# Reordering the depthwise-convolution channel blocks in the first pass: VectorE tap chains, score accumulation, and the matching TensorE and ScalarE waits

A Trainium2 kernel in raw Bass, reviewed for correctness before it was run.

## The reference

~~~python
import numpy as np
import jax
import jax.numpy as jnp
def _softmax(x, axis=-1):
    return jax.nn.softmax(x, axis=axis)
def _gelu(x):
    return jax.nn.gelu(x, approximate=True)
def _silu(x):
    return jax.nn.silu(x)
def _sigmoid(x):
    return jax.nn.sigmoid(x)
def _layernorm(x, axis=-1, eps=1e-5):
    m = jnp.mean(x, axis=axis, keepdims=True)
    v = jnp.var(x, axis=axis, keepdims=True)
    return (x - m) / jnp.sqrt(v + eps)
def _scatter_add(tgt, idx, src, axis=0):
    return tgt.at[idx].add(src)
def _segment_sum(src, seg, n):
    return jax.ops.segment_sum(src, seg, n)
kernel_name = 'mk_conv_preact_d1_conv_nchw192_9b1ea6'
def setup_inputs(seed: int = 0):
    np.random.seed(seed)
    _w = jnp.asarray
    def _rec_inputs():
        import jax
        import jax.numpy as jnp
        _gk = jax.random.key(seed)
        x = -0.0002221 + 1 * jax.random.normal(jax.random.fold_in(_gk, 1), (2, 192, 256, 256), jnp.float32)
        return x
    x = _rec_inputs()
    def _L0_conv_setup():
        import jax, jax.numpy as jnp
        import numpy as np
        DIM = 192
        HEADS = 8
        EPS = 1e-12
        def _l2norm(t):
            n = jnp.sqrt(jnp.sum(t * t, axis=-1, keepdims=True))
            return t / jnp.maximum(n, EPS)
        key = jax.random.key(seed)
        k1, k2, k3, k4 = jax.random.split(key, 4)
        b, c, h, w = (2, DIM, 256, 256)
        x = jax.random.normal(k1, (b, c, h, w), dtype=jnp.float32)
        qkv_w = jax.random.normal(k2, (3 * c, c), dtype=jnp.float32) * (1.0 / np.sqrt(c))
        dw_w = jax.random.normal(k3, (3 * c, 1, 3, 3), dtype=jnp.float32) * (1.0 / 3.0)
        proj_w = jax.random.normal(k4, (c, c), dtype=jnp.float32) * (1.0 / np.sqrt(c))
        temperature = jnp.ones((HEADS, 1, 1), dtype=jnp.float32)
        return {'x': x, 'qkv_w': qkv_w, 'dw_w': dw_w, 'proj_w': proj_w, 'temperature': temperature}
    _L0_conv_all = _L0_conv_setup()
    _L0_conv_in = {k: v for k, v in _L0_conv_all.items() if k in ('qkv_w', 'dw_w', 'proj_w', 'temperature', )}
    del _L0_conv_all
    return {
        "x": x,
        "L0_conv_qkv_w": _L0_conv_in["qkv_w"],
        "L0_conv_dw_w": _L0_conv_in["dw_w"],
        "L0_conv_proj_w": _L0_conv_in["proj_w"],
        "L0_conv_temperature": _L0_conv_in["temperature"],
    }
def reference(x, L0_conv_qkv_w, L0_conv_dw_w, L0_conv_proj_w, L0_conv_temperature):
    import jax
    import jax.numpy as jnp
    def _L0_conv_ref(x, qkv_w, dw_w, proj_w, temperature):
        import jax, jax.numpy as jnp
        import numpy as np
        DIM = 192
        HEADS = 8
        EPS = 1e-12
        def _l2norm(t):
            n = jnp.sqrt(jnp.sum(t * t, axis=-1, keepdims=True))
            return t / jnp.maximum(n, EPS)
        b, c, h, w = x.shape
        qkv = jnp.einsum('oc,bchw->bohw', qkv_w, x)
        qkv = jax.lax.conv_general_dilated(qkv, dw_w, window_strides=(1, 1), padding='SAME', feature_group_count=3 * c, dimension_numbers=('NCHW', 'OIHW', 'NCHW'))
        q, k, v = jnp.split(qkv, 3, axis=1)
        q = q.reshape(b, HEADS, c, -1)
        k = k.reshape(b, HEADS, c, -1)
        v = v.reshape(b, HEADS, c, -1)
        q = _l2norm(q)
        k = _l2norm(k)
        attn = jnp.einsum('bhcn,bhdn->bhcd', q, k) * temperature
        attn = jax.nn.softmax(attn, axis=-1)
        out = jnp.einsum('bhcd,bhdn->bhcn', attn, v)
        out = out.reshape(b, c, h, w)
        out = jnp.einsum('oc,bchw->bohw', proj_w, out)
        return out
    def _gn(v, G=32, eps=1e-5):
        B_, C_, H_, W_ = v.shape
        g = v.reshape(B_, G, C_ // G, H_, W_)
        m = jnp.mean(g, axis=(2, 3, 4), keepdims=True)
        s = jnp.var(g, axis=(2, 3, 4), keepdims=True)
        return ((g - m) / jnp.sqrt(s + eps)).reshape(v.shape)
    def _ln_c(v, eps=1e-6):
        m = jnp.mean(v, axis=1, keepdims=True)
        s = jnp.var(v, axis=1, keepdims=True)
        return (v - m) / jnp.sqrt(s + eps)
    def _ln_t(v, eps=1e-5):
        m = jnp.mean(v, axis=-1, keepdims=True)
        s = jnp.var(v, axis=-1, keepdims=True)
        return (v - m) / jnp.sqrt(s + eps)
    def _to_tokens(v):
        B_, C_, H_, W_ = v.shape
        return v.reshape(B_, C_, H_ * W_).transpose(0, 2, 1)
    def _from_tokens(t, like):
        B_, C_, H_, W_ = like.shape
        return t.transpose(0, 2, 1).reshape(B_, C_, H_, W_)
    x = x + _L0_conv_ref(_gn(x), L0_conv_qkv_w, L0_conv_dw_w, L0_conv_proj_w, L0_conv_temperature)
    return x
_drawn_inputs = setup_inputs
def setup_inputs(seed=0):
    import zlib
    import numpy as np
    out = dict(_drawn_inputs(seed))
    spreads = {'L0_conv_temperature': (1.0, 0.2)}
    factors = {}
    for name, (base, spread) in spreads.items():
        noise = np.random.default_rng([zlib.crc32(name.encode()), seed]).standard_normal(out[name].shape)
        drawn = base * np.exp(spread * noise) if base else spread * noise
        out[name] = jnp.asarray(drawn.astype(out[name].dtype))
    for name, factor in factors.items():
        out[name] = (out[name] * factor).astype(out[name].dtype)
    return out
~~~

## The kernel before

This version passed the check below.

~~~python
from contextlib import ExitStack
import concourse.bass as bass
from concourse import mybir
ALU = mybir.AluOpType
ACT = mybir.ActivationFunctionType
F32 = mybir.dt.float32
AX_X = mybir.AxisListType.X
P = 128
BATCH, C, H, W = 2, 192, 256, 256
HEADS, HC = 8, 24
CHUNKS = 8
RPC = H // CHUNKS
HALF = CHUNKS // 2
REST = C - P
L = HC * CHUNKS
LP = L // 2
SETS, STEPS = RPC + 2, RPC
PAD = W + 2
GROUPS = 32
GN_EPS, NORM_EPS = 1e-5, 1e-12
GN_CHUNK = 4096
GN_CHUNKS = C * H * W // P // GN_CHUNK
BN = 512
PE_CHUNKS = 6
ORDER = (0, 2, 1)
PLACE = (0, 2, 1)
PE_FILLS = PE_CHUNKS // 2
FILLS = PE_FILLS + 12
TAPS = [(dy, dx) for dy in range(3) for dx in range(3)]
BANK = 512
DMA = 16
CONSTS = 12
def conv_preact_kernel(nc, x, w_qkv_t, dw, proj_t, temperature, ident_in, group_avg_in, group_sel_in, out):
    inv_norms = nc.dram_tensor("inv_norms", [2 * C, CHUNKS], F32).ap()
    v_rows = nc.dram_tensor("v_rows", [2, C, CHUNKS, W], F32).ap()
    x_sets = x.rearrange("b c (s r) w -> b c s r w", s=CHUNKS)
    out_sets = out.rearrange("b c (s r) w -> b c s r w", s=CHUNKS)
    x_flat = x.rearrange("b c h w -> b (c h w)").rearrange("b (p k n) -> b p k n", p=P, n=GN_CHUNK)
    with ExitStack() as ctx:
        nc.disable_value_cache = True
        ctx.enter_context(nc.allow_non_contiguous_dma("norms of a few KB are permuted"))
        def sb(name, shape, dt=F32):
            return ctx.enter_context(nc.sbuf_tensor(name, shape, dt))
        def sem(name):
            return ctx.enter_context(nc.semaphore(name))
        w_main = sb("w_main", [P, 3 * C])
        w_rest = sb("w_rest", [P, 3 * C])
        taps = sb("taps", [P, 5, 9])
        proj_main = sb("proj_main", [P, C])
        proj_rest_mem = sb("proj_rest", [P, C])
        proj_rest = proj_rest_mem[REST:P, :]
        ident = sb("ident", [P, P])
        group_avg = sb("group_avg", [P, P])
        group_sel = sb("group_sel", [P, 2, P])
        temp = sb("temp", [LP, HEADS])
        zeros = sb("zeros", [P, W])
        gn = sb("gn", [P, 16])
        gn_scale = sb("gn_scale", [P, 2])
        gn_bias = sb("gn_bias", [P, 2])
        sumsq = sb("sumsq", [P, 3, CHUNKS])
        sq_step = sb("sq_step", [P, 2, 3, CHUNKS])
        nrm = sb("nrm", [P, 4, 3, CHUNKS])
        row_scale = sb("row_scale", [LP, HEADS, 2])
        soft = sb("soft", [LP, 4, HEADS, 2])
        attn_mem = sb("attn_mem", [P, 2 * HEADS * L])
        diag = sb("diag", [P, 9, P])
        x_ring = sb("x_ring", [P, 2, 12, W])
        scores_mem = sb("scores_mem", [P, HEADS * 2 * L])
        u_mem = sb("u_mem", [P, 4 * 3 * CHUNKS * PAD])
        conv_mem = sb("conv_mem", [P, 3 * CHUNKS * W])
        qk_mem = sb("qk_mem", [P, CHUNKS * 2 * 2 * C])
        attn_t = attn_mem[0:LP, :].rearrange("p (g h n) -> p g h n", g=2, h=HEADS)
        junk = attn_mem[:, 0:CHUNKS * W].rearrange("p (s w) -> p s w", s=CHUNKS)
        gn_in = [conv_mem[:, 0:GN_CHUNK], qk_mem[:, 0:GN_CHUNK]]
        bn = qk_mem[:, GN_CHUNK:GN_CHUNK + GN_CHUNKS * (GN_CHUNK // BN) * 6].rearrange("p (k s) -> p k s", s=6)
        scores = scores_mem[0:LP, :].rearrange("p (h n) -> p h n", h=HEADS)
        u1 = u_mem[:, :].rearrange("p (m q s w) -> p m q s w", m=3, q=4, s=CHUNKS)
        conv1 = conv_mem[:, :].rearrange("p (m s w) -> p m s w", m=3, s=CHUNKS)
        qk_t = qk_mem[:, :].rearrange("p (x c s) -> p x c s", x=2, s=CHUNKS)
        logits = qk_mem[0:LP, 0:HEADS * 2 * L].rearrange("p (h g n) -> p h g n", h=HEADS, g=2)
        k_scale = conv_mem[0:LP, 0:HEADS * L].rearrange("p (h n) -> p h n", h=HEADS)
        t0, t1 = 4 * CHUNKS * PAD, 6 * CHUNKS * PAD
        u2_main = u1[:, 0]
        u2_rest = u_mem[:, t0:t1].rearrange("p (q s w) -> p q s w", q=4, s=HALF)
        o = t1
        resid = u_mem[:, o:o + 2 * 12 * W].rearrange("p (q s w) -> p q s w", q=2, s=12)
        o += 2 * 12 * W
        ao_main = u_mem[:, o:o + CHUNKS * W].rearrange("p (s w) -> p s w", s=CHUNKS)
        o += CHUNKS * W
        ao_rest = u_mem[REST:P, o:o + CHUNKS * W].rearrange("p (s w) -> p s w", s=CHUNKS)
        o += CHUNKS * W
        assert o <= 12 * CHUNKS * PAD
        v_main = conv1[:, 0:2]
        v_rest = qk_mem[:, 0:2 * HALF * W].rearrange("p (q s w) -> p q s w", q=2, s=HALF)
        o = 2 * HALF * W
        v_in = qk_mem[0:LP, o:o + 2 * HEADS * W].rearrange("p (h w) -> p h w", h=2 * HEADS)
        o_t = scores_mem[:, :].rearrange("p (x c s) -> p x c s", x=2, s=CHUNKS)
        psum = ctx.enter_context(nc.psum_tensor("psum", [P, 8, BANK], F32))
        consts_loaded = sem("consts_loaded")
        zeroed = sem("zeroed")
        diag_made = sem("diag_made")
        gn_loaded = [sem("gn_loaded0"), sem("gn_loaded1")]
        gn_read = sem("gn_read")
        gn_dve = sem("gn_dve")
        gn_pe = sem("gn_pe")
        gn_act = sem("gn_act")
        gn_step, soft_step = sem("gn_step"), sem("soft_step")
        sums_zeroed = sem("sums_zeroed")
        x1_loaded = [sem("x1_loaded0"), sem("x1_loaded1")]
        x1_normed = sem("x1_normed")
        u1_ready, u1_evac = sem("u1_ready"), sem("u1_evac")
        mac1, conv1_done = sem("mac1"), sem("conv1_done")
        qkt_ready, qkt_evac = sem("qkt_ready"), sem("qkt_evac")
        squared, sq_added = sem("squared"), sem("sq_added")
        scores_ready, scores_added = sem("scores_ready"), sem("scores_added")
        soft_act, soft_dve, soft_pe, soft_dma = sem("soft_act"), sem("soft_dve"), sem("soft_pe"), sem("soft_dma")
        attn_t_evac = sem("attn_t_evac")
        x2_loaded = [sem("x2_loaded0"), sem("x2_loaded1")]
        x2_normed = sem("x2_normed")
        u2_ready, u2_evac = sem("u2_ready"), sem("u2_evac")
        mac2, conv2_done = sem("mac2"), sem("conv2_done")
        v_stored = [sem("v_stored0"), sem("v_stored1")]
        v_loaded = sem("v_loaded")
        ot_ready, ot_evac = sem("ot_ready"), sem("ot_evac")
        ao_ready, ao_evac = sem("ao_ready"), sem("ao_evac")
        proj_ready, resid_done = sem("proj_ready"), sem("resid_done")
        resid_loaded = [sem("resid_loaded0"), sem("resid_loaded1")]
        out_stored = [sem("out_stored0"), sem("out_stored1")]
        block = ctx.enter_context(nc.Block())
        def walk(eng, body):
            for c in range(2, 6):
                body(0, c)
            with eng.Fori(1, STEPS // 4 - 1) as i:
                for c in range(2, 6):
                    body(i, c)
            for c in range(2, 6):
                body(STEPS // 4 - 1, c)
        def first(i, c, t):
            return isinstance(i, int) and 4 * i + c < t
        def at(i, c):
            return 4 * i + c if isinstance(i, int) else None
        def move(i, c, by):
            return i, c + by
        @block.sync
        def _(sp):
            sp.dma_start(w_main[:, :], w_qkv_t[0:P, :]).then_inc(consts_loaded, DMA)
            for half in range(2):
                rows = slice(REST * half, REST * (half + 1))
                sp.dma_start(w_rest[rows, :], w_qkv_t[P:C, :]).then_inc(consts_loaded, DMA)
                sp.dma_start(taps[rows, 4, :], dw[2 * C + P:3 * C, :]).then_inc(consts_loaded, DMA)
            sp.dma_start(taps[:, 0:4, :], dw[0:4 * P, :].rearrange("(m p) k -> p m k", p=P)).then_inc(consts_loaded, DMA)
            sp.dma_start(proj_main[:, :], proj_t[0:P, :]).then_inc(consts_loaded, DMA)
            sp.dma_start(proj_rest, proj_t[P:C, :]).then_inc(consts_loaded, DMA)
            sp.dma_start(ident[:, :], ident_in[:, :]).then_inc(consts_loaded, DMA)
            sp.dma_start(group_avg[:, :], group_avg_in[:, :]).then_inc(consts_loaded, DMA)
            sp.dma_start(group_sel[:, :, :], group_sel_in[:, :, :]).then_inc(consts_loaded, DMA)
            sp.dma_start(temp[:, :], temperature[:, :].partition_broadcast(LP)).then_inc(consts_loaded, DMA)
            def load_set(b, i, c, loaded):
                t, q = at(i, c), c % 2
                sp.wait_ge(consts_loaded, CONSTS * DMA)
                lo, hi = (1 if t == 0 else 0), (CHUNKS - 1 if t == SETS - 1 else CHUNKS)
                if t == 0:
                    row = lambda c0, c1, s0, s1: x_sets[b, c0:c1, s0 - 1:s1 - 1, RPC - 1, :]
                elif t == SETS - 1:
                    row = lambda c0, c1, s0, s1: x_sets[b, c0:c1, s0 + 1:s1 + 1, 0, :]
                else:
                    row = lambda c0, c1, s0, s1: x_sets[b, c0:c1, s0:s1, 4 * i + c - 1, :]
                sp.dma_start(x_ring[:, q, lo:hi, :], row(0, P, lo, hi)).then_inc(loaded[q], DMA)
                sp.dma_start(x_ring[0:REST, q, 8 + lo:12, :], row(P, C, lo, HALF)).then_inc(loaded[q], DMA)
                sp.dma_start(x_ring[REST:P, q, 8:hi + 4, :], row(P, C, HALF, hi)).then_inc(loaded[q], DMA)
            with sp.Fori(0, BATCH) as b:
                def gn_load(k, q):
                    sp.wait_ge(consts_loaded, CONSTS * DMA)
                    sp.dma_start(gn_in[q], x_flat[b, :, k, :]).then_inc(gn_loaded[q], DMA)
                gn_load(0, 0)
                gn_load(1, 1)
                with sp.Fori(1, GN_CHUNKS // 2) as i:
                    for q in range(2):
                        sp.wait_ge(gn_read, b * GN_CHUNKS + 2 * i + q - 1)
                        gn_load(2 * i + q, q)
                load_set(b, 0, 0, x1_loaded)
                load_set(b, 0, 1, x1_loaded)
                def step1(i, c):
                    sp.wait_ge(u1_ready, 6 * (SETS * b + 4 * i + c - 1))
                    load_set(b, i, c, x1_loaded)
                walk(sp, step1)
                sp.wait_ge(soft_dve, 5 * b + 1)
                sp.dma_start(inv_norms.rearrange("(m p) s -> p m s", p=P), nrm[:, 3]).then_inc(soft_dma, DMA)
                sp.wait_ge(soft_dma, DMA * (3 * b + 1))
                q_norms = inv_norms[0:C, :].rearrange("c s -> (c s)").rearrange("(h g p) -> p h g", g=2, p=LP)
                sp.dma_start(row_scale[:, :, :], q_norms).then_inc(soft_dma, DMA)
                k_norms = inv_norms[C:2 * C, :].rearrange("(o c) s -> o (c s)", o=1)
                sp.dma_start(conv_mem[0:LP, 0:HEADS * L], k_norms.partition_broadcast(LP)).then_inc(soft_dma, DMA)
                def load_resid(i, c):
                    q = c % 2
                    r = 4 * i + c - 2
                    sp.wait_ge(consts_loaded, CONSTS * DMA)
                    sp.dma_start(resid[:, q, 0:8, :], x_sets[b, 0:P, :, r, :]).then_inc(resid_loaded[q], DMA)
                    sp.dma_start(resid[0:REST, q, 8:12, :], x_sets[b, P:C, 0:HALF, r, :]).then_inc(resid_loaded[q], DMA)
                    sp.dma_start(resid[REST:P, q, 8:12, :], x_sets[b, P:C, HALF:CHUNKS, r, :]).then_inc(resid_loaded[q], DMA)
                def store_v(i, c):
                    q = c % 2
                    sp.wait_ge(conv2_done, 2 * (STEPS * b + 4 * i + c - 1))
                    sp.dma_start(v_rows[q, 0:P], v_main[:, q]).then_inc(v_stored[q], DMA)
                    sp.dma_start(v_rows[q, P:C, 0:HALF], v_rest[0:REST, q]).then_inc(v_stored[q], DMA)
                    sp.dma_start(v_rows[q, P:C, HALF:CHUNKS], v_rest[REST:P, q]).then_inc(v_stored[q], DMA)
                def load_v(i, c):
                    q = c % 2
                    sp.wait_ge(v_stored[q], 3 * DMA * (STEPS // 2 * b + 2 * i + (c - 2) // 2 + 1))
                    if not first(i, c, 3):
                        sp.wait_ge(ot_ready, 8 * (STEPS * b + 4 * i + c - 2))
                    sp.dma_start(v_in, v_rows[q].rearrange("c s w -> (c s) w").rearrange("(h p) w -> p h w", p=LP)).then_inc(v_loaded, DMA)
                def store_out(i, c):
                    q, r = c % 2, 4 * i + c - 2
                    sp.wait_ge(resid_done, 6 * (STEPS * b + r + 1))
                    sp.wait_ge(consts_loaded, CONSTS * DMA)
                    sp.dma_start(out_sets[b, 0:P, :, r, :], resid[:, q, 0:8, :]).then_inc(out_stored[q], DMA)
                    sp.dma_start(out_sets[b, P:C, 0:HALF, r, :], resid[0:REST, q, 8:12, :]).then_inc(out_stored[q], DMA)
                    sp.dma_start(out_sets[b, P:C, HALF:CHUNKS, r, :], resid[REST:P, q, 8:12, :]).then_inc(out_stored[q], DMA)
                def load_next(i, c):
                    sp.wait_ge(u2_ready, 6 * (SETS * b + 4 * i + c + 1))
                    load_set(b, *move(i, c, 2), x2_loaded)
                load_set(b, 0, 0, x2_loaded)
                load_set(b, 0, 1, x2_loaded)
                load_resid(0, 2)
                load_resid(0, 3)
                for c in (0, 1):
                    load_next(0, c)
                def step2(i, c):
                    if at(i, c) is None or at(i, c) + 2 < SETS:
                        load_next(i, c)
                    if not first(i, c, 3):
                        store_v(*move(i, c, -1))
                        load_v(*move(i, c, -1))
                    if not first(i, c, 5):
                        j, d = move(i, c, -3)
                        store_out(j, d)
                        sp.wait_ge(out_stored[d % 2], 3 * DMA * (STEPS // 2 * b + 2 * j + (d - 2) // 2 + 1))
                        load_resid(j, d + 2)
                walk(sp, step2)
                last = STEPS // 4 - 1
                store_v(last, 5)
                load_v(last, 5)
                store_out(last, 3)
                sp.wait_ge(out_stored[1], 3 * DMA * (STEPS // 2 * b + 2 * last + 1))
                load_resid(last, 5)
                store_out(last, 4)
                store_out(last, 5)
            for q in range(2):
                sp.wait_ge(out_stored[q], 3 * DMA * STEPS // 2 * BATCH)
        @block.tensor
        def _(pe):
            pe.wait_ge(consts_loaded, CONSTS * DMA)
            def x_tile(q, s, n):
                half, l = s // HALF, s % HALF
                rows = slice(REST * half, REST * (half + 1))
                return x_ring[:, q, s:s + n, :], rows, x_ring[rows, q, 8 + l:8 + l + n, :]
            def first_conv1(b, i, c):
                T = SETS * b + 4 * i + c
                pe.wait_ge(x1_normed, T + 1)
                for m in range(3):
                    for half in range(2):
                        g = 2 * m + half
                        if not (first(i, c, 1) and g < 2):
                            pe.wait_ge(u1_evac, 6 * T + g - 1)
                        for j in range(2):
                            x0, rows, x1 = x_tile(c % 2, HALF * half + 2 * j, 2)
                            bank = psum[:, 2 * half + j, :]
                            pe.matmul(bank, w_main[:, P * m:P * (m + 1)], x0, start=True, stop=False)
                            mm = pe.matmul(bank, w_rest[rows, P * m:P * (m + 1)], x1, start=False, stop=True)
                        mm.then_inc(u1_ready, 1)
            def taps_on_pe(b, i, c):
                n = STEPS * b + 4 * i + c - 2
                for j in range(PE_FILLS):
                    if not (first(i, c, 3) and j < 2):
                        pe.wait_ge(qkt_evac, FILLS * n + j - 1)
                    for k, (dy, dx) in enumerate(TAPS):
                        mm = pe.matmul(psum[:, 4 + (c * FILLS + j) % 2, :], diag[:, k, :],
                                       u1[:, 2, (c + 2 + dy) % 4, 2 * j:2 * j + 2, dx:dx + W], start=k == 0, stop=k == 8)
                    mm.then_inc(qkt_ready, 1)
            def transpose_qk(b, i, c, m):
                n = STEPS * b + 4 * i + c - 2
                pe.wait_ge(conv1_done, 3 * n + PLACE[m] + 1)
                for j in range(4):
                    fill = PE_FILLS + 4 * PLACE[m] + j
                    pe.wait_ge(qkt_evac, FILLS * n + fill - 1)
                    for a in range(4):
                        mm = pe.transpose(psum[:, 4 + (c * FILLS + fill) % 2, P * a:P * (a + 1)],
                                          conv1[:, m, HALF * (j % 2) + a, P * (j // 2):P * (j // 2 + 1)], ident[:, :])
                    mm.then_inc(qkt_ready, 1)
            def head_rows(xh, c0):
                return qk_t[:, xh, c0:c0 + HC, :].rearrange("p j s -> p (j s)")
            def make_scores(b, i, c):
                n = STEPS * b + 4 * i + c - 2
                pe.wait_ge(qkt_evac, FILLS * (n + 1))
                for h in range(HEADS):
                    if not (first(i, c, 3) and h < 2):
                        pe.wait_ge(scores_added, 8 * n + h - 1)
                    for g in range(2):
                        for xh in range(2):
                            mm = pe.matmul(psum[0:LP, 6 + h % 2, L * g:L * (g + 1)],
                                           head_rows(xh, HC * h)[:, LP * g:LP * (g + 1)],
                                           head_rows(xh, C + HC * h), start=xh == 0, stop=xh == 1)
                    mm.then_inc(scores_ready, 1)
            def first_conv2(b, i, c):
                T = SETS * b + 4 * i + c
                pe.wait_ge(x2_normed, T + 1)
                for g in range(6):
                    if not (first(i, c, 1) and g < 2):
                        pe.wait_ge(u2_evac, 6 * T + g - 1)
                    if g < 4:
                        x0, rows, x1 = x_tile(c % 2, 2 * g, 2)
                        bank = psum[:, g % 2, :]
                        pe.matmul(bank, w_main[:, 2 * C:2 * C + P], x0, start=True, stop=False)
                        mm = pe.matmul(bank, w_rest[rows, 2 * C:2 * C + P], x1, start=False, stop=True)
                    else:
                        for half in range(2):
                            x0, rows, x1 = x_tile(c % 2, HALF * half + 2 * (g - 4), 2)
                            bank = psum[REST * half:REST * (half + 1), g % 2, :]
                            pe.matmul(bank, w_main[:, 2 * C + P:3 * C], x0, start=True, stop=False)
                            mm = pe.matmul(bank, w_rest[rows, 2 * C + P:3 * C], x1, start=False, stop=True)
                    mm.then_inc(u2_ready, 1)
            def attend(b, i, c):
                n = STEPS * b + 4 * i + c - 2
                pe.wait_ge(v_loaded, DMA * (n + 1))
                for k in range(8):
                    if not (first(i, c, 3) and k < 2):
                        pe.wait_ge(ot_evac, 8 * n + k - 1)
                    xh, h0 = k // 4, 2 * (k % 4)
                    for h in range(h0, h0 + 2):
                        for g in range(2):
                            mm = pe.matmul(psum[:, 2 + k % 2, L * (h - h0):L * (h - h0 + 1)],
                                           v_in[:, 2 * h + g, P * xh:P * (xh + 1)], attn_t[:, g, h, :], start=g == 0, stop=g == 1)
                    mm.then_inc(ot_ready, 1)
                pe.wait_ge(ot_evac, 8 * (n + 1))
                for k in range(8):
                    if not (first(i, c, 3) and k < 2):
                        pe.wait_ge(ao_evac, 8 * n + k - 1)
                    s, c0, c1 = 2 * (k // 2), REST * (k % 2), P + REST * (k % 2)
                    for a in range(4):
                        mm = pe.transpose(psum[:, 4 + k % 2, P * a:P * (a + 1)],
                                          o_t[:, a % 2, c0:c1, s + a // 2], ident[:, :])
                    mm.then_inc(ao_ready, 1)
            def project(b, i, c):
                n = STEPS * b + 4 * i + c - 2
                pe.wait_ge(ao_evac, 8 * (n + 1))
                for g in range(6):
                    if not (first(i, c, 3) and g < 2):
                        pe.wait_ge(resid_done, 6 * n + g - 1)
                    for half in ([0] if g < 4 else [0, 1]):
                        s = 2 * g if g < 4 else HALF * half + 2 * (g - 4)
                        rows, cols = (slice(0, P), slice(0, P)) if g < 4 else (
                            slice(REST * half, REST * (half + 1)), slice(P, C))
                        bank = psum[rows, 6 + g % 2, :]
                        pe.matmul(bank, proj_main[:, cols], ao_main[:, s:s + 2, :], start=True, stop=False)
                        mm = pe.matmul(bank, proj_rest[:, cols], ao_rest[:, s:s + 2, :], start=False, stop=True)
                    mm.then_inc(proj_ready, 1)
            with pe.Fori(0, BATCH) as b:
                pe.wait_ge(diag_made, 1)
                pe.wait_ge(gn_dve, 5 * b + 1)
                pe.matmul(psum[:, 0, 0:2], group_avg[:, :], gn[:, 0:2], start=True, stop=True).then_inc(gn_pe, 1)
                pe.wait_ge(gn_dve, 5 * b + 2)
                pe.matmul(psum[:, 1, 0:2], group_sel[:, 0, :], gn[:, 4:6], start=True, stop=True)
                pe.matmul(psum[:, 1, 2:4], group_sel[:, 1, :], gn[:, 4:6], start=True, stop=True).then_inc(gn_pe, 1)
                for c in range(3):
                    first_conv1(b, 0, c)
                def step1(i, c):
                    if at(i, c) != SETS - 1:
                        first_conv1(b, *move(i, c, 1))
                    taps_on_pe(b, i, c)
                    for m in ORDER:
                        transpose_qk(b, i, c, m)
                    make_scores(b, i, c)
                walk(pe, step1)
                pe.wait_ge(soft_dve, 5 * b + 5)
                for k in range(8):
                    g, h0 = k // 4, 2 * (k % 4)
                    if k >= 2:
                        pe.wait_ge(attn_t_evac, 8 * b + k - 1)
                    for h in range(h0, h0 + 2):
                        for gq in range(2):
                            mm = pe.transpose(psum[0:LP, 4 + k % 2, L * (h - h0) + LP * gq:L * (h - h0) + LP * (gq + 1)],
                                              logits[:, h, gq, LP * g:LP * (g + 1)], ident[0:LP, 0:LP])
                    mm.then_inc(soft_pe, 1)
                pe.wait_ge(attn_t_evac, 8 * (b + 1))
                for c in range(3):
                    first_conv2(b, 0, c)
                def step2(i, c):
                    if at(i, c) != SETS - 1:
                        first_conv2(b, *move(i, c, 1))
                    if not first(i, c, 4):
                        project(b, *move(i, c, -2))
                    if not first(i, c, 3):
                        attend(b, *move(i, c, -1))
                walk(pe, step2)
                last = STEPS // 4 - 1
                project(b, last, 4)
                attend(b, last, 5)
                project(b, last, 5)
        @block.scalar
        def _(act):
            act.wait_ge(zeroed, 1)
            def normalise(b, i, c, loaded, normed):
                t, q = at(i, c), c % 2
                act.wait_ge(loaded[q], 3 * DMA * (SETS // 2 * b + 2 * i + c // 2 + 1))
                lo, hi = (1 if t == 0 else 0), (CHUNKS - 1 if t == SETS - 1 else CHUNKS)
                def norm(p0, p1, s0, s1, k):
                    part = x_ring[p0:p1, q, s0:s1, :]
                    return act.activation(part, part, ACT.Identity, bias=gn_bias[p0:p1, k:k + 1], scale=gn_scale[p0:p1, k:k + 1])
                norm(0, P, lo, hi, 0)
                if lo == 0 and hi == CHUNKS:
                    norm(0, P, 8, 12, 1).then_inc(normed, 1)
                else:
                    out_main, out_rest, rows = (0, 8, slice(0, REST)) if lo else (CHUNKS - 1, 11, slice(REST, P))
                    norm(0, REST, 8 + lo, 12, 1)
                    norm(REST, P, 8, 4 + hi, 1)
                    act.copy(x_ring[:, q, out_main, :], zeros[:, :])
                    act.copy(x_ring[rows, q, out_rest, :], zeros[rows, :]).then_inc(normed, 1)
            def take_u1(b, i, c):
                T = SETS * b + 4 * i + c
                for m in range(3):
                    if not first(i, c, 4):
                        act.wait_ge(conv1_done, 3 * (STEPS * b + 4 * i + c - 4) + PLACE[m] + 1)
                        if m == 2:
                            act.wait_ge(qkt_ready, FILLS * (STEPS * b + 4 * i + c - 4) + PE_FILLS)
                    for half in range(2):
                        act.wait_ge(u1_ready, 6 * T + 2 * m + half + 1)
                        act.activation(u1[:, m, c % 4, HALF * half:HALF * (half + 1), 1:W + 1],
                                       psum[:, 2 * half:2 * half + 2, :].rearrange("p k (s w) -> p (k s) w", s=2),
                                       ACT.Identity).then_inc(u1_evac, 1)
            def take_qk(b, i, c):
                n = STEPS * b + 4 * i + c - 2
                for j in range(PE_FILLS):
                    act.wait_ge(qkt_ready, FILLS * n + j + 1)
                    act.activation(conv1[:, 2, 2 * j:2 * j + 2, :],
                                   psum[:, 4 + (c * FILLS + j) % 2, :].rearrange("p (s w) -> p s w", s=2),
                                   ACT.Identity).then_inc(qkt_evac, 1)
                for m in ORDER:
                    if m == ORDER[0] and not first(i, c, 3):
                        act.wait_ge(scores_ready, 8 * n)
                    for j in range(4):
                        fill = PE_FILLS + 4 * PLACE[m] + j
                        act.wait_ge(qkt_ready, FILLS * n + fill + 1)
                        act.activation(qk_t[:, j // 2, P * m:P * (m + 1), HALF * (j % 2):HALF * (j % 2 + 1)],
                                       psum[:, 4 + (c * FILLS + fill) % 2, :].rearrange("p (s c) -> p c s", s=HALF),
                                       ACT.Identity).then_inc(qkt_evac, 1)
                    if m == ORDER[0] and not first(i, c, 4):
                        act.wait_ge(sq_added, n - 1)
                    if not (first(i, c, 3) and m == ORDER[0]):
                        act.wait_ge(squared, 3 * n + PLACE[m])
                    for s in range(CHUNKS):
                        ins = act.activation(junk[:, s, :], conv1[:, m, s, :], ACT.Square,
                                             accum_out=sq_step[:, c % 2, m, s:s + 1])
                    ins.then_inc(squared, 1)
            def take_u2(b, i, c):
                T = SETS * b + 4 * i + c
                for g in range(6):
                    if g in (0, 4) and not first(i, c, 4):
                        act.wait_ge(conv2_done, 2 * (STEPS * b + 4 * i + c - 4) + g // 4 + 1)
                    act.wait_ge(u2_ready, 6 * T + g + 1)
                    u = u2_main[:, c % 4, 2 * g:2 * g + 2] if g < 4 else u2_rest[:, c % 4, 2 * g - 8:2 * g - 6]
                    act.activation(u[:, :, 1:W + 1], psum[:, g % 2, :].rearrange("p (s w) -> p s w", s=2),
                                   ACT.Identity).then_inc(u2_evac, 1)
            def take_attention(b, i, c):
                n = STEPS * b + 4 * i + c - 2
                if not first(i, c, 3):
                    act.wait_ge(ao_ready, 8 * n)
                for k in range(8):
                    xh, h0 = k // 4, 2 * (k % 4)
                    act.wait_ge(ot_ready, 8 * n + k + 1)
                    act.activation(o_t[:, xh, HC * h0:HC * (h0 + 2), :].rearrange("p c s -> p (c s)"),
                                   psum[:, 2 + k % 2, 0:2 * L],
                                   ACT.Identity).then_inc(ot_evac, 1)
                if not first(i, c, 3):
                    act.wait_ge(proj_ready, 6 * n)
                for k in range(8):
                    act.wait_ge(ao_ready, 8 * n + k + 1)
                    ao = (ao_rest if k % 2 else ao_main)[:, k // 2 * 2:k // 2 * 2 + 2, :]
                    act.activation(ao, psum[REST * (k % 2):P, 4 + k % 2, :].rearrange("p (s w) -> p s w", s=2),
                                   ACT.Identity).then_inc(ao_evac, 1)
            with act.Fori(0, BATCH) as b:
                act.wait_ge(gn_dve, 5 * b + 3)
                act.activation(gn[:, 8:10], gn[:, 6:8], ACT.Sqrt).then_inc(gn_act, 1)
                act.wait_ge(gn_dve, 5 * b + 5)
                for c in range(3):
                    normalise(b, 0, c, x1_loaded, x1_normed)
                    take_u1(b, 0, c)
                normalise(b, 0, 3, x1_loaded, x1_normed)
                def step1(i, c):
                    if at(i, c) != SETS - 1:
                        take_u1(b, *move(i, c, 1))
                    if at(i, c) is None or at(i, c) + 2 < SETS:
                        normalise(b, *move(i, c, 2), x1_loaded, x1_normed)
                    take_qk(b, i, c)
                walk(act, step1)
                act.wait_ge(sq_added, STEPS * (b + 1))
                act.activation(nrm[:, 0], sumsq[:, :, :], ACT.Sqrt).then_inc(soft_act, 1)
                act.wait_ge(soft_dve, 5 * b + 3)
                for h in range(HEADS):
                    for g in range(2):
                        ins = act.activation(logits[:, h, g, :], logits[:, h, g, :], ACT.Exp, bias=soft[:, 1, h, g:g + 1],
                                             accum_out=soft[:, 2, h, g:g + 1])
                ins.then_inc(soft_act, 1)
                for k in range(8):
                    g, h0 = k // 4, 2 * (k % 4)
                    act.wait_ge(soft_pe, 8 * b + k + 1)
                    act.activation(attn_t[:, g, h0:h0 + 2, :], psum[0:LP, 4 + k % 2, 0:2 * L].rearrange("p (h n) -> p h n", h=2),
                                   ACT.Identity).then_inc(attn_t_evac, 1)
                for c in range(3):
                    normalise(b, 0, c, x2_loaded, x2_normed)
                    take_u2(b, 0, c)
                normalise(b, 0, 3, x2_loaded, x2_normed)
                def step2(i, c):
                    if at(i, c) != SETS - 1:
                        take_u2(b, *move(i, c, 1))
                    if at(i, c) is None or at(i, c) + 2 < SETS:
                        normalise(b, *move(i, c, 2), x2_loaded, x2_normed)
                    if not first(i, c, 3):
                        take_attention(b, *move(i, c, -1))
                walk(act, step2)
                take_attention(b, STEPS // 4 - 1, 5)
        @block.vector
        def _(dve):
            dve.wait_ge(consts_loaded, CONSTS * DMA)
            for k in range(9):
                ins = dve.tensor_scalar(diag[:, k, :], ident[:, :], taps[:, 2, k:k + 1], None, ALU.mult)
            ins.then_inc(diag_made, 1)
            def tap_sum(u, c, k, tap, acc, mac, done, before):
                dy, dx = TAPS[k]
                src = u[:, (c + 2 + dy) % 4, :, dx:dx + W]
                if k == 0:
                    ins = dve.tensor_scalar(acc, src, tap[:, 0:1], None, ALU.mult)
                else:
                    dve.wait_ge(mac, before)
                    ins = dve.scalar_tensor_tensor(acc, src, tap[:, k:k + 1], acc, ALU.mult, ALU.add)
                ins.then_inc(*((done, 1) if k == 8 else (mac, 1)))
            with dve.Fori(0, BATCH) as b:
                def gn_chunk(k, q, count):
                    dve.wait_ge(gn_loaded[q], count)
                    for j in range(GN_CHUNK // BN):
                        ins = dve.bn_stats(bn[:, GN_CHUNK // BN * k + j, :], gn_in[q][:, BN * j:BN * (j + 1)])
                    ins.then_inc(gn_read, 1)
                with dve.Fori(0, GN_CHUNKS // 2) as i:
                    for q in range(2):
                        gn_chunk(2 * i + q, q, DMA * (GN_CHUNKS // 2 * b + i + 1))
                dve.wait_ge(gn_read, GN_CHUNKS * (b + 1))
                rows = u_mem[:, :].rearrange("p (r w) -> p r w", w=PAD)
                dve.memset(rows[:, :, 0:1], 0.0)
                dve.memset(rows[:, :, PAD - 1:PAD], 0.0)
                dve.memset(scores_mem[0:LP, :], 0.0)
                dve.memset(sumsq[:, :, :], 0.0).then_inc(sums_zeroed, 1)
                dve.bn_aggr(gn[:, 0:2], bn[:, :, :].rearrange("p k s -> p (k s)")).then_inc(gn_dve, 1)
                dve.wait_ge(gn_pe, 2 * b + 1)
                dve.tensor_copy(gn[:, 4:5], psum[:, 0, 0:1]).then_inc(gn_step, 1)
                dve.tensor_tensor(gn[:, 2:3], gn[:, 0:1], psum[:, 0, 0:1], ALU.subtract).then_inc(gn_step, 1)
                dve.wait_ge(gn_step, 6 * b + 2)
                dve.scalar_tensor_tensor(gn[:, 5:6], gn[:, 2:3], gn[:, 2:3], gn[:, 1:2], ALU.mult, ALU.add).then_inc(gn_dve, 1)
                dve.wait_ge(gn_pe, 2 * b + 2)
                group = psum[:, 1, 0:4].rearrange("p (k v) -> p v k", v=2)
                dve.tensor_scalar(gn[:, 6:8], group[:, 1], GN_EPS, None, ALU.add).then_inc(gn_dve, 1)
                dve.wait_ge(gn_act, b + 1)
                dve.reciprocal(gn[:, 10:12], gn[:, 8:10]).then_inc(gn_step, 1)
                dve.wait_ge(gn_step, 6 * b + 3)
                dve.tensor_tensor(gn[:, 10:12], gn[:, 10:12], gn[:, 6:8], ALU.mult).then_inc(gn_step, 1)
                dve.wait_ge(gn_step, 6 * b + 4)
                dve.tensor_tensor(gn[:, 10:12], gn[:, 10:12], gn[:, 8:10], ALU.add).then_inc(gn_step, 1)
                dve.wait_ge(gn_step, 6 * b + 5)
                dve.tensor_scalar(gn[:, 12:14], gn[:, 10:12], 0.5, None, ALU.mult).then_inc(gn_step, 1)
                dve.wait_ge(gn_step, 6 * b + 6)
                dve.reciprocal(gn_scale[:, :], gn[:, 12:14]).then_inc(gn_dve, 1)
                dve.wait_ge(gn_dve, 5 * b + 4)
                dve.scalar_tensor_tensor(gn_bias[:, :], gn_scale[:, :], -1.0, group[:, 0], ALU.mult, ALU.mult).then_inc(gn_dve, 1)
                def add_scores(i, c, h):
                    n = 8 * (STEPS * b + 4 * i + c - 2) + h
                    dve.wait_ge(scores_ready, n + 1)
                    dve.tensor_tensor(scores[:, h, :], scores[:, h, :], psum[0:LP, 6 + h % 2, 0:2 * L],
                                      ALU.add).then_inc(scores_added, 1)
                def step1(i, c):
                    T, n = SETS * b + 4 * i + c, STEPS * b + 4 * i + c - 2
                    own = u1[:, 2, :, PE_CHUNKS:CHUNKS], conv1[:, 2, PE_CHUNKS:CHUNKS]
                    for k in range(9):
                        if k == 0:
                            dve.wait_ge(u1_evac, 6 * T + 2)
                            if not first(i, c, 3):
                                dve.wait_ge(qkt_ready, FILLS * (n - 1) + PE_FILLS + 4)
                                dve.wait_ge(squared, 3 * n - 2)
                        tap_sum(u1[:, 0], c, k, taps[:, 0], conv1[:, 0], mac1, conv1_done, 24 * n + 2 * k - 1)
                        if k == 0:
                            dve.wait_ge(u1_evac, 6 * T + 6)
                            if not first(i, c, 3):
                                dve.wait_ge(qkt_ready, FILLS * (n - 1) + PE_FILLS + 8)
                                dve.wait_ge(squared, 3 * n - 1)
                        tap_sum(own[0], c, k, taps[:, 2], own[1], mac1, conv1_done, 24 * n + 2 * k)
                    for k in range(9):
                        if k == 0 and not first(i, c, 3):
                            dve.wait_ge(qkt_ready, FILLS * n)
                            dve.wait_ge(squared, 3 * n)
                        tap_sum(u1[:, 1], c, k, taps[:, 1], conv1[:, 1], mac1, conv1_done, 24 * n + 16 + k)
                        if k and not first(i, c, 3):
                            add_scores(*move(i, c, -1), k - 1)
                walk(dve, step1)
                for h in range(HEADS):
                    add_scores(STEPS // 4 - 1, 5, h)
                def small(ins, k):
                    ins.then_inc(soft_step, 1)
                    dve.wait_ge(soft_step, 7 * b + k)
                dve.wait_ge(soft_act, 2 * b + 1)
                small(dve.tensor_scalar(nrm[:, 1], nrm[:, 0], NORM_EPS, None, ALU.max), 1)
                small(dve.reciprocal(nrm[:, 2], nrm[:, 1]), 2)
                small(dve.tensor_tensor(nrm[:, 2], nrm[:, 2], sumsq[:, :, :], ALU.mult), 3)
                small(dve.tensor_tensor(nrm[:, 2], nrm[:, 2], nrm[:, 1], ALU.add), 4)
                small(dve.tensor_scalar(nrm[:, 2], nrm[:, 2], 0.5, NORM_EPS, ALU.mult, ALU.max), 5)
                dve.reciprocal(nrm[:, 3], nrm[:, 2]).then_inc(soft_dve, 1)
                dve.wait_ge(soft_dma, DMA * 3 * (b + 1))
                small(dve.tensor_tensor(row_scale[:, :, :], row_scale[:, :, :],
                                        temp[:, :].rearrange("p (h o) -> p h o", o=1).to_broadcast([LP, HEADS, 2]), ALU.mult), 6)
                for h in range(HEADS):
                    for g in range(2):
                        ins = dve.scalar_tensor_tensor(logits[:, h, g, :], scores[:, h, L * g:L * (g + 1)],
                                                       row_scale[:, h, g:g + 1], k_scale[:, h, :], ALU.mult, ALU.mult)
                ins.then_inc(soft_dve, 1)
                dve.wait_ge(soft_dve, 5 * b + 2)
                small(dve.tensor_reduce(soft[:, 0], logits[:, :, :, :], AX_X, ALU.max), 7)
                dve.tensor_scalar(soft[:, 1], soft[:, 0], -1.0, None, ALU.mult).then_inc(soft_dve, 1)
                dve.wait_ge(soft_act, 2 * b + 2)
                dve.reciprocal(soft[:, 3], soft[:, 2]).then_inc(soft_dve, 1)
                dve.wait_ge(soft_dve, 5 * b + 4)
                flat = logits[:, :, :, :].rearrange("p h g n -> p (h g) n")
                dve.tensor_tensor(flat, flat, soft[:, 3].rearrange("p h (g o) -> p (h g) o", o=1).to_broadcast(
                    [LP, HEADS * 2, L]), ALU.mult).then_inc(soft_dve, 1)
                def add_resid(i, c, g):
                    q, n = c % 2, STEPS * b + 4 * i + c - 2
                    if g == 0:
                        dve.wait_ge(resid_loaded[q], 3 * DMA * (STEPS // 2 * b + 2 * i + (c - 2) // 2 + 1))
                    dve.wait_ge(proj_ready, 6 * n + g + 1)
                    part = resid[:, q, 2 * g:2 * g + 2, :]
                    dve.tensor_tensor(part, part, psum[:, 6 + g % 2, :].rearrange("p (s w) -> p s w", s=2),
                                      ALU.add).then_inc(resid_done, 1)
                def step2(i, c):
                    T, n = SETS * b + 4 * i + c, STEPS * b + 4 * i + c - 2
                    q = c % 2
                    if not first(i, c, 4):
                        dve.wait_ge(v_stored[q], 3 * DMA * (STEPS // 2 * b + 2 * i + (c - 2) // 2))
                    for m in range(2):
                        dve.wait_ge(u2_evac, 6 * T + (4, 6)[m])
                        for k in range(9):
                            tap_sum((u2_main, u2_rest)[m], c, k, taps[:, 3 + m], (v_main, v_rest)[m][:, q], mac2,
                                    conv2_done, 16 * n + 8 * m + k)
                            g = 9 * m + k - 8
                            if 0 <= g < 6 and not first(i, c, 4):
                                add_resid(*move(i, c, -2), g)
                walk(dve, step2)
                for c in (4, 5):
                    for g in range(6):
                        add_resid(STEPS // 4 - 1, c, g)
                for q in range(2):
                    dve.wait_ge(out_stored[q], 3 * DMA * STEPS // 2 * (b + 1))
        @block.gpsimd
        def _(pool):
            pool.memset(zeros[:, :], 0.0).then_inc(zeroed, 1)
            with pool.Fori(0, BATCH) as b:
                def step(i, c):
                    n = STEPS * b + 4 * i + c - 2
                    if first(i, c, 3):
                        pool.wait_ge(sums_zeroed, b + 1)
                    else:
                        pool.wait_ge(sq_added, n)
                    pool.wait_ge(squared, 3 * (n + 1))
                    pool.tensor_tensor(sumsq[:, :, :], sumsq[:, :, :], sq_step[:, c % 2], ALU.add).then_inc(sq_added, 1)
                walk(pool, step)
def kernel(x, L0_conv_qkv_w, L0_conv_dw_w, L0_conv_proj_w, L0_conv_temperature):
    import numpy as np
    import concourse.bacc as bacc
    from concourse.bass_utils import run_bass_kernel_spmd
    p = np.arange(P)
    ident = np.eye(P, dtype=np.float32)
    group_avg = np.where(p[:, None] // 4 == p[None, :] // 4, 0.25, 0.0).astype(np.float32)
    channel = np.stack([p, P + p % REST])
    per_group = C // GROUPS
    group_sel = np.where(p[:, None, None] // 4 == channel[None] // per_group, 0.25, 0.0).astype(np.float32)
    arrays = {
        "x_in": np.ascontiguousarray(x),
        "w_qkv_t": np.ascontiguousarray(np.asarray(L0_conv_qkv_w).T),
        "dw_in": np.ascontiguousarray(np.asarray(L0_conv_dw_w).reshape(3 * C, 9)),
        "proj_t": np.ascontiguousarray(np.asarray(L0_conv_proj_w).T),
        "temperature": np.ascontiguousarray(np.asarray(L0_conv_temperature).reshape(1, HEADS)),
        "ident_in": ident,
        "group_avg_in": group_avg,
        "group_sel_in": group_sel,
    }
    nc = bacc.Bacc("TRN2", target_bir_lowering=False, num_devices=1)
    args = [nc.dram_tensor(name, a.shape, mybir.dt.from_np(a.dtype), kind="ExternalInput").ap()
            for name, a in arrays.items()]
    out = nc.dram_tensor("out_dram", (BATCH, C, H, W), F32, kind="ExternalOutput").ap()
    conv_preact_kernel(nc, *args, out)
    r = run_bass_kernel_spmd(nc, [arrays], core_ids=[0])
    return r.results[0]["out_dram"]
~~~

## The change

The first pass processes its three channel blocks in natural order, which removes the `ORDER` and `PLACE` tables. VectorE runs block 0 interleaved with the previous step's score additions. It then interleaves block 1 with its own two chunks of block 2, so every dependent tap there has an independent instruction beside it. Transposes, evacuations, squares and slot-reuse waits are renumbered to follow the order 0, 1, 2.

~~~diff
--- before.py
+++ after.py
@@ -21,10 +21,8 @@
 GN_CHUNK = 4096
 GN_CHUNKS = C * H * W // P // GN_CHUNK
 BN = 512
 PE_CHUNKS = 6
-ORDER = (0, 2, 1)
-PLACE = (0, 2, 1)
 PE_FILLS = PE_CHUNKS // 2
 FILLS = PE_FILLS + 12
 TAPS = [(dy, dx) for dy in range(3) for dx in range(3)]
 BANK = 512
@@ -279,11 +277,11 @@
                                        u1[:, 2, (c + 2 + dy) % 4, 2 * j:2 * j + 2, dx:dx + W], start=k == 0, stop=k == 8)
                     mm.then_inc(qkt_ready, 1)
             def transpose_qk(b, i, c, m):
                 n = STEPS * b + 4 * i + c - 2
-                pe.wait_ge(conv1_done, 3 * n + PLACE[m] + 1)
+                pe.wait_ge(conv1_done, 3 * n + m + 1)
                 for j in range(4):
-                    fill = PE_FILLS + 4 * PLACE[m] + j
+                    fill = PE_FILLS + 4 * m + j
                     pe.wait_ge(qkt_evac, FILLS * n + fill - 1)
                     for a in range(4):
                         mm = pe.transpose(psum[:, 4 + (c * FILLS + fill) % 2, P * a:P * (a + 1)],
                                           conv1[:, m, HALF * (j % 2) + a, P * (j // 2):P * (j // 2 + 1)], ident[:, :])
@@ -367,9 +365,9 @@
                 def step1(i, c):
                     if at(i, c) != SETS - 1:
                         first_conv1(b, *move(i, c, 1))
                     taps_on_pe(b, i, c)
-                    for m in ORDER:
+                    for m in range(3):
                         transpose_qk(b, i, c, m)
                     make_scores(b, i, c)
                 walk(pe, step1)
                 pe.wait_ge(soft_dve, 5 * b + 5)
@@ -419,9 +417,9 @@
             def take_u1(b, i, c):
                 T = SETS * b + 4 * i + c
                 for m in range(3):
                     if not first(i, c, 4):
-                        act.wait_ge(conv1_done, 3 * (STEPS * b + 4 * i + c - 4) + PLACE[m] + 1)
+                        act.wait_ge(conv1_done, 3 * (STEPS * b + 4 * i + c - 4) + m + 1)
                         if m == 2:
                             act.wait_ge(qkt_ready, FILLS * (STEPS * b + 4 * i + c - 4) + PE_FILLS)
                     for half in range(2):
                         act.wait_ge(u1_ready, 6 * T + 2 * m + half + 1)
@@ -434,21 +432,21 @@
                     act.wait_ge(qkt_ready, FILLS * n + j + 1)
                     act.activation(conv1[:, 2, 2 * j:2 * j + 2, :],
                                    psum[:, 4 + (c * FILLS + j) % 2, :].rearrange("p (s w) -> p s w", s=2),
                                    ACT.Identity).then_inc(qkt_evac, 1)
-                for m in ORDER:
-                    if m == ORDER[0] and not first(i, c, 3):
+                for m in range(3):
+                    if m == 0 and not first(i, c, 3):
                         act.wait_ge(scores_ready, 8 * n)
                     for j in range(4):
-                        fill = PE_FILLS + 4 * PLACE[m] + j
+                        fill = PE_FILLS + 4 * m + j
                         act.wait_ge(qkt_ready, FILLS * n + fill + 1)
                         act.activation(qk_t[:, j // 2, P * m:P * (m + 1), HALF * (j % 2):HALF * (j % 2 + 1)],
                                        psum[:, 4 + (c * FILLS + fill) % 2, :].rearrange("p (s c) -> p c s", s=HALF),
                                        ACT.Identity).then_inc(qkt_evac, 1)
-                    if m == ORDER[0] and not first(i, c, 4):
+                    if m == 0 and not first(i, c, 4):
                         act.wait_ge(sq_added, n - 1)
-                    if not (first(i, c, 3) and m == ORDER[0]):
-                        act.wait_ge(squared, 3 * n + PLACE[m])
+                    if not (first(i, c, 3) and m == 0):
+                        act.wait_ge(squared, 3 * n + m)
                     for s in range(CHUNKS):
                         ins = act.activation(junk[:, s, :], conv1[:, m, s, :], ACT.Square,
                                              accum_out=sq_step[:, c % 2, m, s:s + 1])
                     ins.then_inc(squared, 1)
@@ -583,22 +581,19 @@
                             dve.wait_ge(u1_evac, 6 * T + 2)
                             if not first(i, c, 3):
                                 dve.wait_ge(qkt_ready, FILLS * (n - 1) + PE_FILLS + 4)
                                 dve.wait_ge(squared, 3 * n - 2)
-                        tap_sum(u1[:, 0], c, k, taps[:, 0], conv1[:, 0], mac1, conv1_done, 24 * n + 2 * k - 1)
+                        tap_sum(u1[:, 0], c, k, taps[:, 0], conv1[:, 0], mac1, conv1_done, 24 * n + k)
+                        if k and not first(i, c, 3):
+                            add_scores(*move(i, c, -1), k - 1)
+                    for k in range(9):
                         if k == 0:
                             dve.wait_ge(u1_evac, 6 * T + 6)
                             if not first(i, c, 3):
-                                dve.wait_ge(qkt_ready, FILLS * (n - 1) + PE_FILLS + 8)
-                                dve.wait_ge(squared, 3 * n - 1)
-                        tap_sum(own[0], c, k, taps[:, 2], own[1], mac1, conv1_done, 24 * n + 2 * k)
-                    for k in range(9):
-                        if k == 0 and not first(i, c, 3):
-                            dve.wait_ge(qkt_ready, FILLS * n)
-                            dve.wait_ge(squared, 3 * n)
-                        tap_sum(u1[:, 1], c, k, taps[:, 1], conv1[:, 1], mac1, conv1_done, 24 * n + 16 + k)
-                        if k and not first(i, c, 3):
-                            add_scores(*move(i, c, -1), k - 1)
+                                dve.wait_ge(qkt_ready, FILLS * n)
+                                dve.wait_ge(squared, 3 * n)
+                        tap_sum(u1[:, 1], c, k, taps[:, 1], conv1[:, 1], mac1, conv1_done, 24 * n + 8 + 2 * k - 1)
+                        tap_sum(own[0], c, k, taps[:, 2], own[1], mac1, conv1_done, 24 * n + 8 + 2 * k)
                 walk(dve, step1)
                 for h in range(HEADS):
                     add_scores(STEPS // 4 - 1, 5, h)
                 def small(ins, k):
~~~

## The check

The check is the build for the chip, then a run in the instruction-level simulator with its race detector on. The run must end, and the outputs must be finite and agree with the reference within bounds. The ways it can end:

A. it passes
B. a data race: two accesses to the same memory (SBUF, PSUM or DRAM) that nothing orders, a PSUM bank conflict among them
C. a semaphore race: a wait that different increments can meet, or an increment or clear that is not ordered with a wait and can change what the wait sees
D. deadlock or hang: instructions wait on each other for ever, whether the build finds the cycle, the simulator stops, or the run times out
E. NaN or inf turns up in an output or on the way
F. wrong values: finite, but they differ from the reference by more than the check allows
G. a read of memory that was never written or still holds another tile's data, or an access out of bounds
H. the build refuses the kernel: no space, an operand or instruction that the hardware rules do not allow, or a check of the builder such as low-precision accumulation
I. the chip stops the program with an error

## The review, before the run

Notation: t = 4i+c, n = STEPS·b+t−2, and "own" is the VectorE part of block 2 (chunks 6–7).

**mac1 counts.** Each step gives 24 increments. Block 0 gives 24n+1 to 24n+8, and tap k waits `24 * n + k`, its predecessor. In the second loop, block 1's tap k−1 is increment 24n+8+2k−1 and own's is 24n+8+2k. Both waits match.

**conv1_done.** Block 0 gives 3n+1, block 1 3n+2, own 3n+3. `transpose_qk` waits `3 * n + m + 1`. `take_u1` for set t+1 waits for block m of step n−1, the last VectorE reader of that slot. The extra `qkt_ready` wait covers the TensorE taps. Safe.

**Transpose fills.** `fill = PE_FILLS + 4 * m + j` now runs 3 to 14 in program order on both engines. Banks 4 and 5 alternate, and `fill - 1` frees the right one. Fifteen fills times four steps is even, so parity survives the loop.

**conv1 reuse by VectorE.** Block 0 waits for four transposes and one square group of step n−1. Block 1 and own wait `FILLS * n` and `squared, 3 * n`, which covers everything. Safe.

**Deadlock.** `add_scores` for step n−1 now sits in the first loop of step n. TensorE's `make_scores(n-1)` needs evacuations of step n−1 and additions up to head 5. VectorE reaches those additions with only step n−1 results and set t, which ScalarE evacuated at the start of its step n−1. There is no cycle. The tail still adds the last eight heads.

**Scores, sq_step, junk.** PSUM banks 6 and 7 are still released by `8 * n + h - 1`. `sq_step` is protected by `sq_added, n - 1`. Writes to `junk` by successive blocks are separated by `squared, 3 * n + m`.

**conv1[:, 2, 0:6], written by ScalarE.** This place deserves the least trust. ScalarE copies the TensorE taps into it at the start of `take_qk`, before any `squared` wait. The earlier readers are the transposes and ScalarE's own block-2 squares of step n−1.

The transposes are covered by TensorE order and `qkt_ready`. The squares were formerly covered too: block 2 came second, and block 1's wait for 3n+2 in the same step proved them complete. Block 2 is now last. Its completion, 3n, is next waited for by ScalarE only at block 0's squares, after the three tap copies.

In most steps another path closes this. `take_u1(t+1)` follows the squares on ScalarE. `first_conv1(t+1)` waits for its `u1_evac`, and the taps that ScalarE waits for follow on TensorE.

At t = SETS−1 = 33 neither `take_u1` nor `first_conv1` runs. For batch 0, n = 31, and the block-2 squares of step 30 bring `squared` to 93. The first tap copy waits only for `qkt_ready` FILLS·31+1.

- TensorE reached that point with `qkt_evac` FILLS·31, which ScalarE gave before those squares.
- It also needed `scores_added` 246. VectorE supplies that in its first loop, having waited only for `squared` 3·31−2 = 91.
- Previously the additions came after the 93 wait, so that path also ordered the squares. That is lost.

So the copies into chunks 0–3 (j = 0, 1) follow the square reads by ScalarE queue order alone. For j = 2 the wait on the first copy's evacuation closes it.

ScalarE is a strict FIFO per the Trainium skill (TensorE: Matmul & The Clock Gate), so values should survive. Whether the detector accepts queue order for a read followed by a write is the open question. The kernel never relies on it elsewhere: it gives `junk` eight slots and adds semaphore waits for same-engine rewrites. That suggests completion must be proved.

**Shapes, numerics, space.** Unchanged; each chain sums in the same order, with no new buffers or operands.

Chances: A 0.42, B 0.51, C 0.01, D 0.02, E 0.005, F 0.02, G 0.005, H 0.005, I 0.005.

Forecast: B.

## The result

The version failed with a data race.

~~~text
RaceCondition: Single-core race (core 0)
WRITE(conv_mem) without proper synchronization with prior op READ(conv_mem) which is Activation instruction #1481, but this WRITE is only synchronized with Activation instructions through #1480.
Prior Instruction I-17065 : ACT Activation wait:S[squared]>=R[Activation_tmp_17062] out=[dt.float32@attn_mem_set:[[3072, 128], [1, 256]], dt.float32@sq_step_set+16:[[48, 128], [1, 1]]] in=[dt.float32@conv_mem_set+4096:[[6144, 128], [1, 256]], 0, 1, 0] func=ActivationFunctionType.Square 
Current Instruction I-17082 : ACT Activation wait:S[qkt_ready]>=R[Activation_tmp_17079] out=[dt.float32@conv_mem_set+4096:[[6144, 128], [1, 512]]] in=[dt.float32@psum_set+2560:[[4096, 128], [1, 512]], 0, 1, 0] func=ActivationFunctionType.Identity  update:S[qkt_evac]++1
~~~

## The repair

A later version passed the same check. Against the failing version:

~~~diff
--- before.py
+++ after.py
@@ -428,6 +428,8 @@
                                        ACT.Identity).then_inc(u1_evac, 1)
             def take_qk(b, i, c):
                 n = STEPS * b + 4 * i + c - 2
+                if not first(i, c, 3):
+                    act.wait_ge(squared, 3 * n)
                 for j in range(PE_FILLS):
                     act.wait_ge(qkt_ready, FILLS * n + j + 1)
                     act.activation(conv1[:, 2, 2 * j:2 * j + 2, :],
~~~

## Why

**Fault.** ScalarE rewrites `conv1[:, 2, 0:6]` at the top of `take_qk`, and no semaphore always orders those writes after its own earlier reads of the same bytes. The reads are the block-2 squares of the step before, `act.activation(junk[:, s, :], conv1[:, m, s, :], ACT.Square,`. In `take_qk` the writes wait only for `act.wait_ge(qkt_ready, FILLS * n + j + 1)`.

**Placing the message.** `sq_step_set+16` is `c % 2` = 0, m = 2, s = 0, and `conv_mem_set+4096` is block 2, chunk 0. The writer reads `psum_set+2560`, which is bank 5, so its c is odd and j = 0.

The instruction number fixes the trip, counting each activation or copy as one and waits as none.
- Batch 0 has one Sqrt and 29 instructions before the steps, which makes 30.
- A step has 6 + 2 + 3 + 36 = 47. Thirty steps (t = 2 to 31) give 1410.
- Normalising set 33 takes five instructions instead of two, which adds 3 and brings the total to 1443.
- Step t = 32 normalises nothing. It has 6 evacuations of u1, 3 tap copies, 12 for block 0, 12 for block 1 and 4 evacuations for block 2, which reaches 1480.

So #1481 is the first block-2 square of t = 32 (n = 30). #1480 is the last evacuation before it, the one that brings `qkt_evac` to FILLS·31. The writer is the j = 0 tap copy of t = 33 (n = 31).

**Why the proof stops at #1480.** `make_scores` of n = 30 waits for `qkt_evac` FILLS·31, and the taps of t = 33 follow it on TensorE. That reaches #1480 and no further.

In earlier steps `take_u1` of the next set follows the squares, and `first_conv1` waits for its `u1_evac` before the taps. At t = 33 = SETS−1 the guard `if at(i, c) != SETS - 1:` skips both.

**What the change removed.** Two paths had covered t = 33.
- Block 2 was second in `ORDER`. Block 1's squares then waited for 3n+2 = 92, which was block 2's own increment. With `for m in range(3):` block 2 is last, and 93 is next awaited by ScalarE only at block 0's squares, after the tap copies.
- `add_scores` stood behind `dve.wait_ge(squared, 3 * n)`, 93 at n = 31. `make_scores` of n = 30 needs `scores_added` 8·30+6 = 246, so TensorE inherited that order. The additions now stand in VectorE's first loop, behind `dve.wait_ge(squared, 3 * n - 2)`, which is 91.

By the waits, keeping either path would have ordered these copies after the squares (not run).

**Repair.** `act.wait_ge(squared, 3 * n)` before the copies is 93 at n = 31. The increment sits on the last block-2 square of n = 30, so all eight reads are complete before the first copy. It is a cure, because it creates the missing order, and it cannot hang, because ScalarE issued those increments earlier.

The exemption `first(i, c, 3)` is only t = 2. In batch 1 the squares of batch 0 are already covered by `act.wait_ge(sq_added, STEPS * (b + 1))`, since GpSimd waits for `squared` before each addition.

In steps before t = 33 the new wait repeats an order that already held. It also makes block 0's own `squared, 3 * n` wait redundant after t = 2. The renumbered fills, the `mac1` counts and the `conv1_done` waits are untouched by the repair, and the version with it passes.

**Not settled.** The run stopped at the first report. The j = 1 copy at t = 33 and the same step of batch 1 have the same gap by the code (not run).

## On a chip

Harm is unlikely but not excluded. The Trainium skill (TensorE: Matmul & The Clock Gate) calls ScalarE's queue strict FIFO, and the skill's ScalarE: Activation LUTs measures back-to-back ACTIVATEs overlapping by only about 93 ns, while by the code six further squares lie between the read of chunk 1 and the first copy. No measurement shown covers a write after a read on ScalarE itself, and nothing was run on a chip.

## The review in hindsight

The review named the cause and the letter. The deciding step was to follow the one buffer that ScalarE both reads late and rewrites early, and then ask where the usual cover path is absent: "At t = SETS−1 = 33 neither `take_u1` nor `first_conv1` runs."

Its numbers hold against the message. `qkt_evac` FILLS·31 is exactly instruction #1480, the point the checker gives, and the reader and writer are the pair it described at n = 30 and n = 31. It also saw that two changes were needed for the gap: block 2 moved last, and the score additions moved ahead of the 93 wait.

The one thing it left open was whether the checker accepts queue order on one engine for a read followed by a write. It kept 0.42 on a pass for that reason. The result answers it: the checker did not accept queue order for this pair.

## What to carry to other kernels

When blocks are reordered, list what each removed or moved wait proved as a side effect, including about an engine's own earlier reads. Then test the first and last trips separately, because a guard that skips a stage there also removes the orderings that stage carried. Here the race detector did not accept ScalarE's queue order for a write after a read, so such a write needs a wait, direct or through other engines, that covers the completion of the read, or an explicit drain between the two.
